# A change to a kernel

A Trainium2 kernel in raw Bass. Each change is traced through the code before it is run; then its result is given, and at the end why.

## The inputs

From the reference program:

~~~python
kernel_name = 'mk_adaln_d1_jaxref_r8_92bda3'
~~~

The reference program's inputs, by name, type and shape:

~~~text
L0_attn_x: float32 [4, 1024, 128]
L0_attn_Wq: float32 [128, 128]
L0_attn_Wk: float32 [128, 128]
L0_attn_Wv: float32 [128, 128]
L0_attn_Wo: float32 [128, 128]
L0_ffn_rw1: float32 [128, 128]
L0_ffn_rb1: float32 [128]
L0_ffn_rw2: float32 [128, 8]
L0_ffn_rb2: float32 [8]
L0_ffn_we1: float32 [8, 128, 512]
L0_ffn_be1: float32 [8, 512]
L0_ffn_we2: float32 [8, 512, 128]
L0_ffn_be2: float32 [8, 128]
L0_c: float32 [4, 128]
L0_wmod: float32 [128, 768]
~~~

## The kernel

This version passes the check below. Parts that the changes do not touch are left out, as marked.

~~~python
from contextlib import ExitStack
import concourse.bass as bass
import concourse.mybir as mybir
import numpy as np
F32 = mybir.dt.float32
BF16 = mybir.dt.bfloat16
I32 = mybir.dt.int32
ALU = mybir.AluOpType
ACT = mybir.ActivationFunctionType
AX = mybir.AxisListType
P = 128
B, S, D = 4, 1024, 128
HEADS, HD = 16, 8
NE, HID = 8, 512
NT = S // P
GH = 4
# ... lines 17 to 20 left out
BANK = 512
# ... lines 22 to 24 left out
ROW_TILE = P // 2
# ... lines 26 to 37 left out
SETS = 3
# ... lines 39 to 47 left out
WRING = 4
# ... lines 49 to 58 left out
class Count:
    def __init__(self):
        self.seen = 0
    def at(self, n):
        self.seen = max(self.seen, n)
        return n
    def more(self, n=1):
        return self.at(self.seen + n)
# ... lines 67 to 70 left out
def build(nc, t):
    with ExitStack() as ctx:
        def sb(name, shape, dt=F32):
            return ctx.enter_context(nc.sbuf_tensor(name, shape, dt))
        def scratch(name, shape, dt):
            return nc.dram_tensor(name, shape, dt, kind="Internal").ap()
        k = {
# ... lines 78 to 82 left out
            "mod": sb("mod", [P, B, 6, D]),
# ... lines 84 to 88 left out
            "before": sb("before", [P, P]),
# ... lines 90 to 93 left out
            "weights_in": ctx.enter_context(nc.semaphore("weights_in")),
        }
        k["routing"] = routing(nc, ctx, k)
        with ExitStack() as operands:
            for name in ("q_set", "k_set"):
                k[name] = [operands.enter_context(nc.sbuf_tensor(f"{name}{i}", [P, 2, S], BF16)) for i in range(SETS)]
            k["v_grp"] = [operands.enter_context(nc.sbuf_tensor(f"v_grp{i}", [P, NT, GH, 32], F32))
                          for i in range(2)]
            k["set_in"] = [operands.enter_context(nc.semaphore(f"set_in{i}")) for i in range(SETS)]
# ... lines 103 to 111 left out
MINUS_ONES = float(np.array([0xBF80BF80], np.uint32).view(np.float32)[0])
def load_set(sp, k, group):
    i = group % SETS
    for dst, src in ((k["q_set"][i], k["q_terms"]), (k["k_set"][i], k["k_terms"])):
        for r in range(2):
            row = ROW_TILE * r
            sp.dma_start(dst[row:row + TERM_ROWS, :, :],
                         src[:, group, r].rearrange("t f u n -> t f (u n)")).then_inc(k["set_in"][i], 16)
def stored_by(b, part):
    return 16 * 2 * b * sum(term[0] == part for term in TERMS)
def store_parts(sp, k, b):
    for part in range(3):
        for qk, name in enumerate(("q_terms", "k_terms")):
            terms = k[name].rearrange("t (b g) r f u n -> t b (g r f u) n", b=B)
            sp.wait_ge(k["part_ready"][part], 2 * b + qk + 1)
            for n, term in enumerate(TERMS):
                if term[qk] == part:
                    sp.dma_start(terms[n, b], k["parts"][qk][:, part, :]).then_inc(k["part_stored"][part], 16)
def prepare(nc, t, k):
    with ExitStack() as ctx:
        def sb(name, shape, dt=F32):
            return ctx.enter_context(nc.sbuf_tensor(name, shape, dt))
        def sem(name):
            return ctx.enter_context(nc.semaphore(name))
        c_t = sb("c_t", [P, B])
        silu_cb = sb("silu_cb", [P, B, P])
# ... lines 138 to 145 stand in the diff
        scale = sb("scale", [P, B, NT])
        shift = sb("shift", [P, B, NT])
        xn = sb("xn", [P, NT, D])
        xm = sb("xm", [P, NT, D])
        h = sb("h", [P, NT, D])
        h_t = sb("h_t1", [P, S])
        rot = [sb(f"rot{i}", [P, S]) for i in range(2)]
        rest = [sb(f"rest{i}", [P, S]) for i in range(2)]
        parts, part_ready, part_stored = k["parts"], k["part_ready"], k["part_stored"]
        ps = [ctx.enter_context(nc.psum_tensor(f"prep{i}", [P, 2 * BANK], F32)) for i in range(4)]
        ps_t, ps_q, ps_k, ps_v = ps
        c_in, wmod_in, weights_in, rope_in = sem("c_in"), sem("wmod_in"), sem("qkv_weights_in"), sem("rope_in")
        first_x_in = [sem(f"first_x_in{half}") for half in range(2)]
        x_in = [sem(f"x_in{b}") for b in range(1, B)]
# ... lines 160 to 166 stand in the diff
        mod_ready = sem("mod_ready")
# ... lines 168 to 180 stand in the diff
        @block.sync
# ... lines 182 to 202 stand in the diff
            pool.memset(k["rsqrt_exp"][:], -0.5).then_inc(ident_zeroed, 1)
            pool.memset(k["ident"][:], 0.0).then_inc(ident_zeroed, 1)
            pool.memset(k["ident16"][:], 0.0).then_inc(ident_zeroed, 1)
            pool.wait_ge(ident_zeroed, 3)
            for m in ("ident", "ident16"):
                pool.affine_select(out=k[m][:], in_=k[m][:], compare_op=ALU.not_equal, fill=1.0, base=0,
                                   pattern=[[-1, P]], channel_multiplier=1).then_inc(ident_ready, 1)
# ... lines 210 to 232 stand in the diff
        @block.scalar
        def _(act):
            act.dma_start(c_t[:], t["c_t"]).then_inc(c_in, 16)
            act.dma_start(wmod[:], t["wmod"]).then_inc(wmod_in, 16)
            act.wait_ge(c_in, 16)
            act.activation(silu_cb[:], c_t[:].unsqueeze(2).to_broadcast([P, B, P]), ACT.Silu).then_inc(silu_cb_ready, 1)
            mod = k["mod"][:].rearrange("p b s d -> p (b s d)")
            def copy_mod(b):
                act.wait_ge(mod_ps_ready, b + 1)
# ... lines 242 to 276 stand in the diff
        def _(dve):
            own = Count()
            def link(ins):
                ins.then_inc(dve_done, 1)
                dve.wait_ge(dve_done, own.more())
            def norm_variance(b):
                for half in range(2):
                    if b == 0:
                        dve.wait_ge(first_x_in[half], 16)
                    elif half == 0:
                        dve.wait_ge(x_in[b - 1], 16)
                    for i in range(half * NT // 2, (half + 1) * NT // 2):
                        dve.bn_stats(stats[:, b, i, :], k["x"][:, b, i, :]).then_inc(dve_done, 1)
                dve.wait_ge(dve_done, own.more(NT))
                for i in range(NT):
                    dve.bn_aggr(mean_var[:, b, i, :], stats[:, b, i, :]).then_inc(dve_done, 1)
                dve.wait_ge(dve_done, own.more(NT))
                dve.tensor_scalar(var_eps[:, b], mean_var[:, b, :, 1], EPS, None, ALU.add).then_inc(var_ready, 1)
            def norm_shift(b):
# ... lines 296 to 321 stand in the diff
                    dve.wait_ge(qk_ps_ready, 2 * b + qk + 1)
                    dve.tensor_tensor(rot[qk][:], ps[1 + qk][:], rope[:], ALU.mult).then_inc(rot_ready, 1)
                for qk in range(2):
# ... lines 325 to 350 stand in the diff
            pe.wait_ge(wmod_in, 16)
            for b in range(B):
                for half in range(2):
                    ins = pe.matmul(ps[b][:, half * BANK:half * BANK + 3 * D], silu_cb[:, b, :],
                                    wmod[:, half * 3 * D:(half + 1) * 3 * D], start=True, stop=True)
                ins.then_inc(mod_ps_ready, 1)
            pe.wait_ge(ident_ready, 2)
# ... lines 358 to 364 stand in the diff
                        pe.wait_ge(mod_copied, 2)
                    for i in range(n * NT // 2, (n + 1) * NT // 2):
                        ins = pe.transpose(ps_t[:, i * P:(i + 1) * P], h[:, i, :], k["ident"][:])
                    ins.then_inc(h_t_ps_ready, 1)
                for qk, w in enumerate((wq, wk)):
                    if b:
                        pe.wait_ge(rot_ready, 2 * (b - 1) + qk + 1)
                    else:
                        pe.wait_ge(mod_copied, 2 * (qk + 2))
                    for c in range(2):
                        pe.wait_ge(h_t_ready, 2 * b + c + 1)
                        ins = pe.matmul(ps[1 + qk][:, c * BANK:(c + 1) * BANK], w[:], h_t[:, c * BANK:(c + 1) * BANK],
                                        start=True, stop=True)
                    ins.then_inc(qk_ps_ready, 1)
# ... lines 379 to 382 left out
                for i in range(NT):
                    ins = pe.matmul(ps_v[:, i * P:(i + 1) * P], h_t[:, i * P:(i + 1) * P], wv[:],
                                    start=True, stop=True)
                ins.then_inc(v_ps_ready, 1)
# ... lines 387 to 405 left out
def score_slots():
# ... lines 407 to 414 left out
    return {what: n for n, what in enumerate(order)}
# ... lines 416 to 422 left out
def attend(nc, t, k):
    with ExitStack() as ctx:
        def sb(name, shape, dt=F32):
            return ctx.enter_context(nc.sbuf_tensor(name, shape, dt))
        def psum(name, shape, dt=F32):
            return ctx.enter_context(nc.psum_tensor(name, shape, dt))
        def sem(name):
            return ctx.enter_context(nc.semaphore(name))
        q_set, k_set, set_in, v_grp = (k[name] for name in ("q_set", "k_set", "set_in", "v_grp"))
        probs = sb("probs", [P, RING, GH, BANK])
# ... lines 433 to 437 left out
        ctx_t = [sb(f"ctx_t{i}", [P, BANK]) for i in range(2)]
        turned = [sb(f"turned{i}", [P, BANK]) for i in range(2)]
        inv_sum = [sb(f"inv_sum{i}", [P, 4 * GH]) for i in range(2)]
        ps_max = [psum(f"ps_max{i}", [P, 2 * BANK]) for i in range(2)]
        ps_scores = [psum(f"ps_scores{i}", [P, BANK]) for i in range(BANKS_S)]
        ps_ctx = psum("ps_ctx", [P, BANK])
        rows_in = [sem(f"rows_in{i}") for i in range(SETS)]
# ... lines 445 to 461 left out
        def _(sp):
            def negated_rows(h):
                g, c = h // 2, h % 2
                sp.wait_ge(slot_taken, SLOT["negated", h] + 1)
                for head in range(GH):
                    row = ROW_TILE * (head % 2) + TERM_ROWS
                    sp.dma_start(q_set[g % SETS][row:row + 3, head // 2, c * BANK:(c + 1) * BANK],
                                 max_rows[h % 2][head * 3 * HT:(head + 1) * 3 * HT, :]
                                 ).then_inc(rows_in[g % SETS], 16)
# ... lines 471 to 474 left out
            def load_weights():
                w_all, w_down = k["w_all"], k["w_down"]
                sp.dma_start(w_all[:, :, W_UP:W_B1], t["we1"].rearrange("e d h -> d e h")).then_inc(k["weights_in"], 16)
                sp.dma_start(w_all[:, :, W_B1:W_B2], t["be1"]).then_inc(k["weights_in"], 16)
                for e in range(NE):
                    sp.dma_start(w_all[:, e, W_B2:W_END],
# ... lines 481 to 486 stand in the diff
            per_group = 9
            negated_rows(1)
            for g in range(1, NG):
                clear_slots((g - 1) * per_group, per_group)
                if g == 8:
                    load_weights()
                for c in range(2):
                    negated_rows(2 * g + c)
                    if c or g + SETS - 1 >= NG:
                        continue
                    sp.wait_ge(set_used, g)
                    load_set(sp, k, g + SETS - 1)
        @block.gpsimd
        def _(pool):
            def fill(g):
                if g >= 2:
                    pool.wait_ge(v_used, g - 1)
                pool.tensor_copy(v_grp[g % 2][:, :, :, 0:HD].rearrange("p t h f -> p (t h) f"),
                                 k["v"][:, g].rearrange("p t (h f) -> p (t h) f", h=GH)).then_inc(v_ready, 1)
            def norm_ctx(chunk):
# ... lines 507 to 510 left out
                pool.tensor_tensor(out, view[:, :, :, 0:HD],
                                   inv_sum[chunk % 2][:].rearrange("p (t h) -> p t h", h=GH).unsqueeze(3)
                                   .to_broadcast([P, 4, GH, HD]), ALU.mult).then_inc(r.ctx_ready, 1)
            def split_max(h):
# ... lines 515 to 517 left out
                pool.wait_ge(max_step, max_steps.more())
                pool.tensor_tensor(max_rest[:], top[:], out[:, :, 0, :], ALU.subtract).then_inc(max_step, 1)
                pool.wait_ge(max_step, max_steps.more())
                pool.tensor_copy(out[:, :, 1, :], max_rest[:]).then_inc(max_step, 1)
                pool.wait_ge(max_step, max_steps.more())
                pool.tensor_tensor(out[:, :, 2, :], max_rest[:], out[:, :, 1, :],
                                   ALU.subtract).then_inc(max_parts_ready, 1)
            def step(s):
# ... lines 526 to 533 left out
                if 0 <= b < EARLY:
                    if n == 10:
                        pool.wait_ge(slot_taken, SLOT["proj1", b] + 1)
                        rows.gate(b)
                        rows.residual(b)
                    if n == 17:
                        route.scale(b)
                        rows.norm(b, 0)
                        rows.norm(b, 1)
                    if n == 20:
                        rows.modulate(b)
                        rows.shift(b)
                    if n == 26:
                        rows.update(b)
                    for half in range(2):
                        if n == ROUTE_AT[f"router{half}"] + 1:
                            pool.wait_ge(slot_taken, SLOT[f"router{half}", b] + 1)
                            route.silu(half)
# ... lines 552 to 554 left out
                    if n == 47:
                        if b == 0:
                            pool.wait_ge(k["slots_cleared"], 16 * CLEARS)
                        route.destinations(b, 0)
                        route.scatter(b, 0, range(NT))
                        places.weights(b)
                    if n == 52:
                        route.destinations(b, 1)
                        route.scatter(b, 1, range(NT))
            for g in range(2):
                fill(g)
            route = route_on_pool(pool, k, r)
            rows = route_rows(pool, k, r, r.pool_step, r.pool_steps, 4)
            places = route_places(pool, k, r, r.pool_step, r.pool_steps)
# ... lines 569 to 574 stand in the diff
        @block.tensor
        def _(pe):
            def max_scores(n):
                g, u, tile, c = n // UNITS, n // 2 % 2, n % UNITS // 4, n % 2
                if n % UNITS == 0:
                    pe.wait_ge(set_in[g % SETS], 16 * LOADS * (g // SETS + 1))
                if n >= 2:
                    pe.wait_ge(max_taken, n - 1)
                for r in range(2):
                    rows = slice(ROW_TILE * r, ROW_TILE * r + TERM_ROWS)
                    ins = pe.matmul(ps_max[n % 2][:, r * BANK:(r + 1) * BANK],
                                    q_set[g % SETS][rows, u, tile * P:(tile + 1) * P],
                                    k_set[g % SETS][rows, u, c * BANK:(c + 1) * BANK],
                                    start=True, stop=True)
                ins.then_inc(max_scores_ready, 1)
# ... lines 590 to 594 left out
            def scores(s, place):
                head, g, c, tile = place, s // STEPS, s // NT % 2, s % NT
                if s % NT == 0 and place == 0:
                    pe.wait_ge(rows_in[g % SETS], 16 * GH * (2 * (g // SETS) + c + 1))
                bank = bank_of((s, place))
                r, u = head % 2, head // 2
                operand = slice(ROW_TILE * r, ROW_TILE * r + SCORE_ROWS)
                pe.matmul(bank[:], k_set[g % SETS][operand, u, tile * P:(tile + 1) * P],
                          q_set[g % SETS][operand, u, c * BANK:(c + 1) * BANK],
                          start=True, stop=True).then_inc(slot_ready, 1)
            def add_ctx(s):
# ... lines 606 to 611 left out
                for head in range(GH):
                    ins = pe.matmul(ps_ctx[32 * head:32 * head + 32, :], v_grp[g % 2][:, tile, head, :],
                                    probs[:, s % RING, head, :], start=tile == 0, stop=tile == NT - 1)
                    if head == 0 and s % STEPS == STEPS - 1:
                        ins.then_inc(set_used, 1)
                    if head == 0 and s % STEPS == 0 and s:
                        ins.then_inc(v_used, 1)
                ins.then_inc(ctx_added, 1)
# ... lines 620 to 625 left out
            def turn_ctx(chunk):
                bank = bank_of(("turned", chunk))
                pe.wait_ge(ctx_t_ready, chunk + 1)
                for i in range(4):
                    ins = pe.transpose(bank[:, i * P:(i + 1) * P], ctx_t[chunk % 2][:, i * P:(i + 1) * P],
                                       k["ident"][:])
                ins.then_inc(slot_ready, 1)
            def step(s):
# ... lines 634 to 645 left out
                for what, n in beside(s):
                    if what == "negated":
                        turn_negated(n)
                    elif what == "turned":
# ... lines 650 to 652 left out
            route = route_on_pe(pe, k, r)
            def route_slot(what, b):
                if what == "ctx0":
                    pe.wait_ge(r.ctx_ready, CHUNKS // B * (b + 1))
                if what in ("turn0", "turn1"):
                    pe.wait_ge(r.h_ready, b + 1)
# ... lines 659 to 664 left out
                route.run(what, b, bank_of((what, b))).then_inc(slot_ready, 1)
# ... lines 666 to 677 left out
        def _(act):
            def exp(s, place):
# ... lines 680 to 683 left out
                act.activation(probs[:, s % RING, place, :], ps_scores[n % BANKS_S][:], ACT.Exp,
                               scale=float(HD) ** -0.5).then_inc(slot_taken, 1)
            def copy_ctx(chunk):
                act.wait_ge(ctx_added, NT * (chunk + 1))
                act.copy(ctx_t[chunk % 2][:], ps_ctx[:]).then_inc(ctx_t_ready, 1)
            def copy_turned(chunk):
# ... lines 690 to 693 left out
                act.copy(turned[chunk % 2][:], ps_scores[n % BANKS_S][:]).then_inc(slot_taken, 1)
            def copy_negated(h):
                n = SLOT["negated", h]
                act.wait_ge(slot_ready, n + 1)
                if h >= 2:
                    act.wait_ge(rows_in[(h - 2) // 2 % SETS], 16 * GH * (2 * ((h - 2) // 2 // SETS) + h % 2 + 1))
# ... lines 700 to 721 left out
            route = route_on_act(act, k, r, own_silu=False)
            def route_slot(what, b):
# ... lines 724 to 731 left out
                route.take(what, ps_scores[n % BANKS_S]).then_inc(slot_taken, 1)
# ... lines 733 to 740 left out
        def _(dve):
# ... lines 742 to 783 left out
            route = route_on_dve(dve, k, r)
# ... lines 785 to 798 left out
def routing(nc, ctx, k):
    def sb(name, shape, dt=F32):
        return ctx.enter_context(nc.sbuf_tensor(name, shape, dt))
    def sem(name):
        return ctx.enter_context(nc.semaphore(name))
    r = Routing()
    r.wo, r.rw1, r.rw2, r.rb1, r.rb2, r.before = (k[name] for name in ("wo", "rw1", "rw2", "rb1", "rb2", "before"))
    r.h = sb("h2", [P, NT, SLOT_W])
    r.stats, r.mean_var = sb("stats2", [P, NT, 6]), sb("mean_var2", [P, NT, 2])
    r.var_eps, r.scale = sb("var_eps2", [P, NT]), sb("scale2", [P, NT])
# ... lines 809 to 821 left out
    r.both = sb("both", [P, PAD + NT, NE])
# ... lines 823 to 845 left out
    r.h_ready = sem("h2_ready")
# ... lines 847 to 853 left out
    r.pool_step, r.pool_steps = sem("route_pool_step"), Count()
# ... lines 855 to 858 left out
def route_buffers(r, sb, suffix, ctx_t=None, attn=None):
    r.ctx_t = sb(f"route_ctx_t{suffix}", [P, S]) if ctx_t is None else ctx_t
    r.attn = sb(f"route_attn{suffix}", [P, NT, D]) if attn is None else attn
    r.gated = sb(f"route_gated{suffix}", [P, NT, D])
    r.xn = sb(f"route_xn{suffix}", [P, NT, D])
    r.h_t, r.router_act = sb(f"route_h_t{suffix}", [P, S]), sb(f"router_act{suffix}", [P, S])
    r.router_in = r.gated[:].rearrange("p t d -> p (t d)")
# ... lines 866 to 868 left out
def route_rows(eng, k, r, step, steps, parts):
    def mod(b, i, at):
        return k["mod"][:, b, i, :].unsqueeze(1).to_broadcast([P, at.stop - at.start, D])
    def by_parts(op):
# ... lines 873 to 875 left out
        eng.wait_ge(step, steps.more(parts))
    def gate(b):
        by_parts(lambda at: eng.tensor_tensor(r.gated[:, at], r.attn[:, at], mod(b, 2, at), ALU.mult))
    def residual(b):
        by_parts(lambda at: eng.tensor_tensor(k["x"][:, b, at], k["x"][:, b, at], r.gated[:, at], ALU.add))
        eng.sem_inc(r.x1_ready, 1)
    def norm(b, half):
        if half == 0:
            eng.wait_ge(r.scale_ready, b + 1)
        for i in range(half * NT // 2, (half + 1) * NT // 2):
            eng.tensor_scalar(r.xn[:, i, :], k["x"][:, b, i, :], r.mean_var[:, i, 0:1], r.scale[:, i:i + 1],
                              ALU.subtract, ALU.mult).then_inc(step, 1)
        eng.wait_ge(step, steps.more(NT // 2))
    def modulate(b):
        by_parts(lambda at: eng.tensor_tensor(r.xn[:, at], r.xn[:, at], mod(b, 4, at), ALU.mult))
    def shift(b):
        if b:
            eng.wait_ge(r.scattered, scattered_by(b - 1, 1))
        by_parts(lambda at: eng.tensor_tensor(r.h[:, at, 0:D], r.xn[:, at], mod(b, 3, at), ALU.add))
        eng.sem_inc(r.h_ready, 1)
    def update(b):
        by_parts(lambda at: eng.tensor_tensor(r.gated[:, at], r.h[:, at, 0:D], mod(b, 5, at), ALU.mult))
        by_parts(lambda at: eng.tensor_tensor(k["x"][:, b, at], k["x"][:, b, at], r.gated[:, at], ALU.add))
        eng.sem_inc(r.x2_ready, 1)
    rows = Steps()
    rows.gate = gate
    rows.residual = residual
    rows.norm = norm
    rows.modulate = modulate
    rows.shift = shift
    rows.update = update
    return rows
def route_on_pool(pool, k, r):
    def tables():
# ... lines 910 to 918 left out
        pool.tensor_scalar(r.rb1_half[:], r.rb1[:], 0.5, None, ALU.mult).then_inc(r.tables_ready, 1)
        pool.wait_ge(r.tables_ready, 10)
        for e in range(NE):
            pool.memset(r.order[:, e:e + 1], float(NE - e)).then_inc(r.tables_ready, 1)
            pool.memset(r.lower[:, e, 0:max(e, 1)], float(e > 0)).then_inc(r.tables_ready, 1)
            for stage in range(2):
                for slot in (r.first_slot, r.next_slot):
                    pool.memset(slot[stage][:, e:e + 1],
                                float(P * (FIRST_ROOM[stage] + ROOM[stage] * e))).then_inc(r.tables_ready, 1)
# ... lines 928 to 933 stand in the diff
    def destinations(b, n):
        if n == 0:
            pool.wait_ge(r.slot_ready, b + 1)
        if b or n:
            pool.wait_ge(r.scattered, scattered_by(b, n - 1))
        pool.tensor_scalar(r.h[:].bitcast(I32)[:, :, D], r.token[:], float(S * (B * n + b)), None, ALU.add).then_inc(r.destined, 1)
# ... lines 940 to 944 left out
    def silu(half):
        for i in range(2):
            at = slice(half * BANK + i * BANK // 2, half * BANK + (i + 1) * BANK // 2)
            pool.tensor_tensor(r.router_act[:, at], r.router_act[:, at], r.router_in[:, at],
                               ALU.mult).then_inc(r.pool_step, 1)
        pool.wait_ge(r.pool_step, r.pool_steps.more(2))
        for i in range(2):
            at = slice(half * BANK + i * BANK // 2, half * BANK + (i + 1) * BANK // 2)
            pool.tensor_tensor(r.router_act[:, at], r.router_act[:, at], r.router_in[:, at],
                               ALU.add).then_inc(r.act_ready, 1)
# ... lines 955 to 960 stand in the diff
    return steps
def route_on_act(act, k, r, own_silu):
    to = {"ctx": r.ctx_t, "turn": r.h_t}
    def take(what, bank):
        if what == "counts":
            return act.copy(r.counted[:].rearrange("p k t e -> p (k t e)"), bank[:, 0:2 * (PAD + NT) * NE])
        half = int(what[-1])
        columns = slice(half * BANK, (half + 1) * BANK)
        tiles = slice(half * NT // 2, (half + 1) * NT // 2)
        if what[:-1] == "logits":
            return act.activation(r.logit_in[:, tiles].rearrange("p t e -> p (t e)"), bank[:, 0:NT // 2 * NE],
                                  ACT.Copy, scale=1.0 if own_silu else 0.5)
        if what[:-1] == "router":
            if own_silu:
                return act.activation(r.router_act[:, columns], bank[:], ACT.Silu, bias=r.rb1[:])
            act.activation(r.router_act[:, columns], bank[:], ACT.Tanh, bias=r.rb1_half[:], scale=0.5)
            return act.activation(r.router_in[:, columns], bank[:], ACT.Identity, bias=r.rb1[:])
        if what[:-1] == "proj":
            return act.copy(r.attn[:, tiles, :], bank[:].rearrange("p (t d) -> p t d", d=D))
        return act.copy(to[what[:-1]][:, columns], bank[:])
    def tanh(b):
        act.wait_ge(r.gap_ready, b + 1)
        act.activation(r.tanh_gap[:], r.gap[:], ACT.Tanh, scale=0.5).then_inc(r.tanh_ready, 1)
    steps = Steps()
    steps.take = take
    steps.tanh = tanh
    return steps
def route_places(eng, k, r, step, steps):
    wide = [P, NT, NE]
    def link(ins):
        ins.then_inc(step, 1)
        eng.wait_ge(step, steps.more())
    def total(out, of, f4, f2):
        link(eng.tensor_tensor(f4, of[..., 0:4], of[..., 4:8], ALU.add))
        link(eng.tensor_tensor(f2, f4[..., 0:2], f4[..., 2:4], ALU.add))
        link(eng.tensor_tensor(out, f2[..., 0], f2[..., 1], ALU.add))
    def slots(b, stage):
        room = r.next_slot[stage]
        before, of, back = r.counted[:, 0, PAD:], r.counted[:, 1], 1
        for run in r.run:
            link(eng.tensor_tensor(run[:, PAD:], of[:, PAD:], of[:, PAD - back:PAD + NT - back], ALU.add))
            of, back = run[:], 2 * back
        link(eng.tensor_tensor(r.place_in[:], before, of[:, PAD - 1:PAD + NT - 1], ALU.add))
        link(eng.tensor_tensor(r.place_all[:], r.place_in[:], room[:].unsqueeze(1).to_broadcast(wide), ALU.add))
        eng.tensor_tensor(room[:], room[:], of[:, PAD + NT - 1], ALU.add).then_inc(step, 1)
        for n in range(2):
            eng.tensor_tensor(r.place_of[:, n], r.chosen[:, n], r.place_all[:], ALU.mult).then_inc(step, 1)
        eng.wait_ge(step, steps.more(3))
# ... lines 1009 to 1011 left out
    def weights(b):
        eng.wait_ge(r.tanh_ready, b + 1)
        eng.tensor_scalar(r.weight[:, b, 0, :], r.tanh_gap[:], 0.5, 0.5, ALU.mult, ALU.add).then_inc(step, 1)
        eng.tensor_scalar(r.weight[:, b, 1, :], r.tanh_gap[:], -0.5, 0.5, ALU.mult, ALU.add).then_inc(step, 1)
        eng.wait_ge(step, steps.more(2))
# ... lines 1017 to 1020 left out
def route_on_dve(dve, k, r):
    step, steps = r.dve_step, r.dve_steps
    def link(ins):
        ins.then_inc(step, 1)
        dve.wait_ge(step, steps.more())
    def stats(b, tile):
# ... lines 1027 to 1029 left out
        steps.more()
    def variance(b):
        dve.wait_ge(step, steps.seen)
        for i in range(NT):
            dve.bn_aggr(r.mean_var[:, i, :], r.stats[:, i, :]).then_inc(step, 1)
        dve.wait_ge(step, steps.more(NT))
        dve.tensor_scalar(r.var_eps[:], r.mean_var[:, :, 1], EPS, None, ALU.add).then_inc(r.var_ready, 1)
    wide = [P, NT, NE]
    def over_e(v):
        return v[:].unsqueeze(2).to_broadcast(wide)
    def add_bias():
        link(dve.tensor_tensor(r.logit[:], r.logit_in[:], r.rb2[:].unsqueeze(1).to_broadcast(wide), ALU.add))
    def top(n):
        of = r.logit if n == 0 else r.left
        link(dve.tensor_reduce(r.top[n][:], of[:], axis=AX.X, op=ALU.max))
        link(dve.tensor_tensor(r.cand[0][:], of[:], over_e(r.top[n]), ALU.is_equal))
    def first_of(n):
        link(dve.tensor_tensor(r.cand[1][:], r.cand[0][:], r.order[:].unsqueeze(1).to_broadcast(wide), ALU.mult))
# ... lines 1048 to 1053 left out
    def both():
        dve.tensor_tensor(r.both[:, PAD:, :], r.chosen[:, 0], r.chosen[:, 1], ALU.add).then_inc(r.both_ready, 1)
# ... lines 1056 to 1068 left out
    def tiles(stage):
        n, at = TILES[stage], sum(TILES[:stage])
# ... lines 1071 to 1079 left out
        dve.tensor_tensor(r.end[:], r.start[:], r.tiles_f[:], ALU.add).then_inc(step, 1)
        dve.tensor_scalar(r.skip[:], r.tiles_f[:], -1.0, float(ROOM[stage]), ALU.mult, ALU.add).then_inc(step, 1)
        dve.wait_ge(step, steps.more(2))
        link(dve.tensor_tensor(r.ended[:, 0:n], r.end[:].unsqueeze(1).to_broadcast(wide), number, ALU.is_le))
        dve.tensor_reduce(r.expert_f[:, 0:n], r.ended[:, 0:n], axis=AX.X, op=ALU.add).then_inc(step, 1)
        dve.tensor_tensor(r.skipped[:, 0:n], r.ended[:, 0:n], r.skip[:].unsqueeze(1).to_broadcast(wide),
                          ALU.mult).then_inc(step, 1)
        dve.wait_ge(step, steps.more(2))
# ... lines 1088 to 1100 left out
def route_on_pe(pe, k, r):
# ... lines 1102 to 1105 left out
    def run(what, b, bank):
# ... lines 1107 to 1111 left out
        half = int(what[-1])
        if what[:-1] == "logits":
            for i in range(NT // 2):
                tile = half * NT // 2 + i
                ins = pe.matmul(bank[:, i * NE:(i + 1) * NE], r.router_act[:, tile * P:(tile + 1) * P], r.rw2[:],
# ... lines 1117 to 1120 left out
        for i in range(NT // 2):
            tile = half * NT // 2 + i
            out = bank[:, i * P:(i + 1) * P]
            if what[:-1] == "ctx":
                ins = pe.transpose(out, k["ctx"][:, b % 2, tile, :], k["ident"][:])
            elif what[:-1] == "turn":
                ins = pe.transpose(out, r.h[:, tile, 0:D], k["ident"][:])
            else:
                ins = pe.matmul(out, r.ctx_t[:, tile * P:(tile + 1) * P], r.wo[:], start=True, stop=True)
        return ins
    steps = Steps()
    steps.source = source
    steps.run = run
# ... lines 1134 to 1137 left out
def mix(nc, t, k):
    with ExitStack() as ctx:
        def sb(name, shape, dt=F32):
            return ctx.enter_context(nc.sbuf_tensor(name, shape, dt))
        def psum(name, shape, dt=F32):
            return ctx.enter_context(nc.psum_tensor(name, shape, dt))
        def sem(name):
            return ctx.enter_context(nc.semaphore(name))
# ... lines 1146 to 1152 left out
        ps_t = [psum(f"ps_slots_t{i}", [P, BANK]) for i in range(2)]
# ... lines 1154 to 1222 left out
        def _(pool):
            route = route_on_pool(pool, k, r)
# ... lines 1225 to 1240 left out
            for half in range(2):
# ... lines 1242 to 1246 left out
                pool.tensor_tensor(second, second, gated_weight[1][:, part], ALU.mult).then_inc(second_ready, 1)
        @block.scalar
        def _(act):
            route = route_on_act(act, k, r, own_silu=True)
            def turned_rows(n):
                act.wait_ge(slots_turned, n + 1)
                act.copy(slots_t[n % 2][:], ps_t[n % 2][:, 0:P]).then_inc(slots_t_ready, 1)
            def hidden(n):
                act.wait_ge(up_ready, n + 1)
                for c in range(HC):
                    ins = act.activation(hid[n % 2][:, c, :], ps_up[n % 2][:, c * P:(c + 1) * P], ACT.Silu,
                                         bias=w_tile[n % WRING][:, W_B1 + c:W_B1 + c + 1])
                ins.then_inc(hid_ready, 1)
# ... lines 1260 to 1262 left out
            for n in range(ALL_TILES):
# ... lines 1264 to 1267 left out
                for what in route_in_mix(n):
                    act.wait_ge(route_ready, ROUTE.index(what) + 1)
                    route.take(what, ps_r[ROUTE.index(what) % ROUTE_BANKS]).then_inc(route_taken, 1)
# ... lines 1271 to 1273 left out
        def _(dve):
            route = route_on_dve(dve, k, r)
# ... lines 1276 to 1283 left out
            def add_bias(n):
# ... lines 1285 to 1287 left out
                dve.tensor_tensor(y[n % YRING][:], ps_down[n % 2][:, 0:D], w_tile[n % WRING][:, W_B2:W_END],
                                  ALU.add).then_inc(y_ready, 1)
            def link(ins):
                ins.then_inc(combine_step, 1)
                dve.wait_ge(combine_step, combine_steps.more())
# ... lines 1293 to 1302 left out
            def gate_sum(b, part):
                tiles = rows[b % EARLY][0][:, part]
                gate = k["mod"][:, b, 5, :].unsqueeze(1).to_broadcast([P, part.stop - part.start, D])
                link(dve.tensor_tensor(tiles, tiles, gate, ALU.mult))
            def add_to_x(b, part, halves):
                if part.start == 0:
                    dve.wait_ge(r.x2_ready, b + 1)
                dve.tensor_tensor(k["x"][:, b, part], k["x"][:, b, part], rows[b % EARLY][0][:, part],
                                  ALU.add).then_inc(out_ready, halves)
            def gate_weight(n):
                if n == 0:
                    dve.wait_ge(out_ready, 2 * 2)
                dve.tensor_tensor(gated_weight[n][:], k["mod"][:, LATE, 5, :].unsqueeze(1).to_broadcast([P, NT, D]),
                                  r.weight[:, LATE, n].unsqueeze(2).to_broadcast([P, NT, D]),
                                  ALU.mult).then_inc(gated_ready, 1)
            def add_late(half):
# ... lines 1319 to 1328 left out
                dve.tensor_tensor(x, x, second, ALU.add).then_inc(out_ready, 1)
# ... lines 1330 to 1396 left out
        def _(pe):
            route = route_on_pe(pe, k, r)
            def turn_slots(n):
                pe.wait_ge(slots_loaded[n % QRING], 16 * (n // QRING + 1))
                pe.transpose(ps_t[n % 2][:, 0:P], slots_in[n % QRING][:, 0:D], k["ident"][:]).then_inc(slots_turned, 1)
            def up(n):
                pe.wait_ge(w_ready, n + 1)
                pe.wait_ge(slots_t_ready, n + 1)
                for c in range(HC):
                    ins = pe.matmul(ps_up[n % 2][:, c * P:(c + 1) * P], w_tile[n % WRING][:, c * P:(c + 1) * P],
                                    slots_t[n % 2][:], start=True, stop=True)
                ins.then_inc(up_ready, 1)
            def down(n):
# ... lines 1410 to 1413 left out
                for c in range(HC):
                    ins = pe.matmul(ps_down[n % 2][:, 0:D], hid[n % 2][:, c, :], w_down[:, e, c, :],
                                    start=c == 0, stop=c == HC - 1)
                ins.then_inc(down_ready, 1)
            def route_bank(what):
# ... lines 1419 to 1421 left out
                if what in ("turn0", "turn1"):
                    pe.wait_ge(r.h_ready, LATE + 1)
# ... lines 1424 to 1427 left out
                route.run(what, LATE, ps_r[n % ROUTE_BANKS]).then_inc(route_ready, 1)
# ... lines 1429 to 1477 left out
~~~

## The check

Each version is built for the chip and then run in the instruction-level simulator with its race detector on. The run must end, and the outputs must be finite and agree with the reference within bounds. A version can fail by a data race, a semaphore race, a deadlock, NaN or inf, wrong values, a read of memory that it has not written, or a refusal by the build. The simulator fills memory that was never written with NaN and refuses most reads of bytes that still belong to an earlier tile. The race detector takes semaphore waits and drains, with what follows from them, as order. Queue order serves between TensorE's matmuls and transposes, except in the row-tile case below; on another engine it does not order a compute instruction's write after an earlier compute instruction's read, whatever the distance. It also counts as data races, when nothing orders them, two engines on one PSUM bank and 32-partition quadrant, reads included; two matmuls from different row tiles of one tiling mode into one bank and quadrant; and two Pool instructions in which different Q7 cores both read or both write the same 16 partitions, the cores being counted from each operand's start partition. A wait on an engine's compute instruction covers its earlier compute instructions. Most reads of SBUF or PSUM bytes last written under another tensor's name are refused, padding included.

## Change 1, to the kernel above

~~~diff
--- before.py
+++ after.py
@@ -138,8 +138,6 @@
         wmod = sb("wmod", [P, 6 * D])
         wq, wk, wv = sb("wq", [P, D]), sb("wk", [P, D]), sb("wv", [P, D])
         rope = sb("rope", [P, S])
-        g_sign = sb("g_sign", [P, B * 2, D])
-        g_size = sb("g_size", [P, B * 2, D])
         stats = sb("stats", [P, B, NT, 6])
         mean_var = sb("mean_var", [P, B, NT, 2])
         var_eps = sb("var_eps", [P, B, NT])
@@ -160,7 +158,7 @@
         later_consts_in = sem("later_consts_in")
         ident_zeroed, ident_ready = sem("ident_zeroed"), sem("ident_ready")
         zeros_ready = sem("zeros_ready")
-        constants_ready = sem("constants_ready")
+        ones_set = sem("ones_set")
         silu_cb_ready = sem("silu_cb_ready")
         mod_ps_ready = sem("mod_ps_ready")
         mod_copied = sem("mod_copied")
@@ -168,13 +166,15 @@
         dve_done = sem("prep_dve_done")
         var_ready, scale_ready, shift_ready = sem("var_ready"), sem("scale_ready"), sem("shift_ready")
         xn_ready = sem("xn_ready")
-        xm_ready = sem("xm_ready")
-        h_ready = sem("h_ready")
+        xm_ready, first_xm_ready = sem("xm_ready"), sem("first_xm_ready")
+        h_ready, first_h_ready = sem("h_ready"), sem("first_h_ready")
         h_t_ps_ready, h_t_ready = sem("h_t_ps_ready"), sem("h_t_ready")
         qk_ps_ready, v_ps_ready, v_taken = sem("qk_ps_ready"), sem("v_ps_ready"), sem("v_taken")
         rot_ready, rest_ready = sem("rot_ready"), sem("rest_ready")
         block = ctx.enter_context(nc.Block())
         HALF = [slice(0, NT // 2), slice(NT // 2, NT)]
+        def by_pool(b, n):
+            return 2 * b + n if b else 1
         x_rows = t["x"].rearrange("b (t p) d -> p b t d", p=P)
         later_loads = [(k["wo"], t["wo_t"]), (k["rw1"], t["rw1"]), (k["rw2"], t["rw2"]), (k["rb1"], t["rb1"]),
                        (k["rb2"], t["rb2"].to_broadcast([P, NE])), (k["before"], t["before"])]
@@ -182,21 +182,22 @@
         def _(sp):
             for n, half in enumerate(HALF):
                 sp.dma_start(k["x"][:, 0, half], x_rows[:, 0, half]).then_inc(first_x_in[n], 16)
+            sp.dma_start(k["x"][:, 1], x_rows[:, 1]).then_inc(x_in[0], 16)
             for dst, src in ((wq, t["wq_t"]), (wk, t["wk_t"]), (wv, t["wv_t"])):
                 sp.dma_start(dst[:], src).then_inc(weights_in, 16)
-            sp.dma_start(k["x"][:, 1], x_rows[:, 1]).then_inc(x_in[0], 16)
+            sp.dma_start(k["x"][:, 2], x_rows[:, 2]).then_inc(x_in[1], 16)
             sp.dma_start(rope[:], t["rope"]).then_inc(rope_in, 16)
-            for b in range(2, B):
-                sp.dma_start(k["x"][:, b], x_rows[:, b]).then_inc(x_in[b - 1], 16)
+            sp.dma_start(k["x"][:, 3], x_rows[:, 3]).then_inc(x_in[2], 16)
             for dst, src in later_loads:
                 sp.dma_start(dst[:], src).then_inc(later_consts_in, 16)
             store_parts(sp, k, 0)
             for part in range(3):
                 sp.wait_ge(part_stored[part], stored_by(1, part))
-            for g in range(SETS):
-                load_set(sp, k, g)
-            for b in range(1, B):
-                store_parts(sp, k, b)
+            load_set(sp, k, 0)
+            store_parts(sp, k, 1)
+            store_parts(sp, k, 2)
+            load_set(sp, k, 1)
+            store_parts(sp, k, 3)
             sp.wait_ge(later_consts_in, 16 * len(later_loads))
         @block.gpsimd
         def _(pool):
@@ -210,23 +211,37 @@
             def norm_scale(b):
                 pool.wait_ge(var_ready, b + 1)
                 pool.tensor_tensor(scale[:, b], var_eps[:, b], k["rsqrt_exp"][:], ALU.pow).then_inc(scale_ready, 1)
-            def modulate(b):
+            def modulate(b, halves):
                 shape = [P, NT // 2, D]
                 pool.wait_ge(mod_ready, b + 1)
-                for n, half in enumerate(HALF):
+                for n in halves:
+                    half = HALF[n]
                     pool.wait_ge(xn_ready, 2 * b + n + 1)
                     pool.tensor_tensor(xm[:, half], xn[:, half], k["mod"][:, b, 1, :].unsqueeze(1).to_broadcast(shape),
                                        ALU.mult).then_inc(xm_ready, 1)
-                    pool.wait_ge(xm_ready, 2 * b + n + 1)
+                    pool.wait_ge(xm_ready, by_pool(b, n))
                     if b:
                         pool.wait_ge(h_t_ps_ready, 2 * b - 1 + n)
                     pool.tensor_tensor(h[:, half], xm[:, half], k["mod"][:, b, 0, :].unsqueeze(1).to_broadcast(shape),
                                        ALU.add).then_inc(h_ready, 1)
-            pool.memset(k["v_grp"][0][:], 0.0).then_inc(zeros_ready, 1)
-            pool.memset(k["v_grp"][1][:], 0.0).then_inc(zeros_ready, 1)
-            for b in range(B):
-                norm_scale(b)
-                modulate(b)
+            def minus_ones(i):
+                for r in range(2):
+                    pool.memset(k["k_set"][i][ROW_TILE * r + 32:ROW_TILE * (r + 1), :, :].bitcast(F32),
+                                MINUS_ONES).then_inc(ones_set, 1)
+                    pool.wait_ge(ones_set, 2 * i + r + 1)
+            for i in range(2):
+                pool.memset(k["v_grp"][i][:], 0.0).then_inc(zeros_ready, 1)
+            pool.wait_ge(zeros_ready, 2)
+            minus_ones(0)
+            minus_ones(1)
+            norm_scale(0)
+            norm_scale(1)
+            modulate(0, (0,))
+            norm_scale(2)
+            modulate(1, (0, 1))
+            norm_scale(3)
+            modulate(2, (0, 1))
+            modulate(3, (0, 1))
             pool.memset(k["zero_rows"][:], 0.0).then_inc(ident_zeroed, 1)
             pool.wait_ge(ident_zeroed, 4)
             pool.memset(k["zero_rows"][:].rearrange("p (r w) -> p r w", w=SLOT_W).bitcast(I32)[:, :, D:], NOWHERE)
@@ -242,35 +257,44 @@
                 for half in range(2):
                     at = (2 * b + half) * 3 * D
                     act.copy(mod[:, at:at + 3 * D], ps[b][:, half * BANK:half * BANK + 3 * D]).then_inc(mod_copied, 1)
-            def norm_rows(b):
+            def norm_rows(b, n):
                 act.wait_ge(shift_ready, b + 1)
-                for n in range(2):
-                    if b:
-                        act.wait_ge(xm_ready, 2 * (b - 1) + n + 1)
-                    for i in range(n * NT // 2, (n + 1) * NT // 2):
-                        ins = act.activation(xn[:, i, :], k["x"][:, b, i, :], ACT.Identity,
-                                             bias=shift[:, b, i:i + 1], scale=scale[:, b, i:i + 1])
-                    ins.then_inc(xn_ready, 1)
+                if b == 1 and n == 1:
+                    act.wait_ge(first_xm_ready, 1)
+                elif b:
+                    act.wait_ge(xm_ready, by_pool(b - 1, n))
+                for i in range(n * NT // 2, (n + 1) * NT // 2):
+                    ins = act.activation(xn[:, i, :], k["x"][:, b, i, :], ACT.Identity,
+                                         bias=shift[:, b, i:i + 1], scale=scale[:, b, i:i + 1])
+                ins.then_inc(xn_ready, 1)
+            def turned_rows(b, c):
+                if b:
+                    act.wait_ge(v_ps_ready, b)
+                act.wait_ge(h_t_ps_ready, 2 * b + c + 1)
+                act.copy(h_t[:, c * BANK:(c + 1) * BANK],
+                         ps_t[:, c * BANK:(c + 1) * BANK]).then_inc(h_t_ready, 1)
             copy_mod(0)
-            norm_rows(0)
+            norm_rows(0, 0)
+            norm_rows(0, 1)
             for b in range(1, B):
                 copy_mod(b)
+            for c in range(2):
+                turned_rows(0, c)
+                norm_rows(1, c)
             v_of = k["v"].rearrange("p (b g) t f -> p b g t f", b=B)
             for b in range(B):
-                if b:
-                    act.wait_ge(v_ps_ready, b)
-                for c in range(2):
-                    act.wait_ge(h_t_ps_ready, 2 * b + c + 1)
-                    act.copy(h_t[:, c * BANK:(c + 1) * BANK],
-                             ps_t[:, c * BANK:(c + 1) * BANK]).then_inc(h_t_ready, 1)
-                if b + 1 < B:
-                    norm_rows(b + 1)
+                if b + 2 < B:
+                    norm_rows(b + 2, 0)
+                    norm_rows(b + 2, 1)
                 for part, (made, whole) in enumerate(((rot_ready, rot), (rest_ready, rest))):
                     if b:
                         act.wait_ge(part_stored[part], stored_by(b, part))
                     for qk in range(2):
                         act.wait_ge(made, 2 * b + qk + 1)
                         act.copy(parts[qk][:, part, :], whole[qk][:]).then_inc(part_ready[part], 1)
+                if b + 1 < B:
+                    turned_rows(b + 1, 0)
+                    turned_rows(b + 1, 1)
                 act.wait_ge(v_ps_ready, b + 1)
                 act.copy(v_of[:, b], ps_v[:].rearrange("p (t g f) -> p g t f", t=NT, g=GROUPS)).then_inc(v_taken, 1)
         @block.vector
@@ -296,26 +320,32 @@
                 dve.wait_ge(scale_ready, b + 1)
                 dve.scalar_tensor_tensor(out=shift[:, b], in0=mean_var[:, b, :, 0], scalar=-1.0, in1=scale[:, b],
                                          op0=ALU.mult, op1=ALU.mult).then_inc(shift_ready, 1)
-            def minus_ones(i):
-                for r in range(2):
-                    dve.memset(k["k_set"][i][ROW_TILE * r + 32:ROW_TILE * (r + 1), :, :].bitcast(F32), MINUS_ONES)
             norm_variance(0)
-            minus_ones(0)
+            norm_variance(1)
             trio = k["mod"][:].rearrange("p b (u s) d -> p b u s d", u=2)
             dve.wait_ge(mod_copied, 1)
-            dve.tensor_scalar(trio[:, 0, 0, 1, :], trio[:, 0, 0, 1, :], 1.0, None, ALU.add).then_inc(mod_ready, 1)
+            link(dve.tensor_scalar(trio[:, 0, 0, 1, :], trio[:, 0, 0, 1, :], 1.0, None, ALU.add))
+            dve.sem_inc(mod_ready, 1)
             norm_shift(0)
-            minus_ones(1)
             dve.wait_ge(zeros_ready, 2)
             for i in range(2):
                 dve.memset(k["v_grp"][i][:, :, :, HD:HD + 1], 1.0)
-            norm_variance(1)
+            norm_variance(2)
+            norm_shift(1)
+            shape = [P, NT // 2, D]
+            dve.wait_ge(xn_ready, 2)
+            link(dve.tensor_tensor(xm[:, HALF[1]], xn[:, HALF[1]], k["mod"][:, 0, 1, :].unsqueeze(1).to_broadcast(shape),
+                                   ALU.mult))
+            dve.sem_inc(first_xm_ready, 1)
+            dve.tensor_tensor(h[:, HALF[1]], xm[:, HALF[1]], k["mod"][:, 0, 0, :].unsqueeze(1).to_broadcast(shape),
+                              ALU.add).then_inc(first_h_ready, 1)
             dve.wait_ge(mod_copied, 2 * B)
-            dve.tensor_scalar(trio[:, 1:, 0, 1, :], trio[:, 1:, 0, 1, :], 1.0, None, ALU.add).then_inc(dve_done, 1)
-            dve.wait_ge(dve_done, own.more())
+            link(dve.tensor_scalar(trio[:, 1:, 0, 1, :], trio[:, 1:, 0, 1, :], 1.0, None, ALU.add))
             dve.sem_inc(mod_ready, B - 1)
-            norm_shift(1)
-            minus_ones(2)
+            norm_shift(2)
+            for r in range(2):
+                dve.memset(k["k_set"][2][ROW_TILE * r + 32:ROW_TILE * (r + 1), :, :].bitcast(F32), MINUS_ONES)
+            norm_variance(3)
             dve.wait_ge(rope_in, 16)
             for b in range(B):
                 for qk in range(2):
@@ -325,26 +355,14 @@
                     dve.wait_ge(part_ready[0], 2 * b + qk + 1)
                     dve.tensor_tensor(rest[qk][:], rot[qk][:], parts[qk][:, 0, :],
                                       ALU.subtract).then_inc(rest_ready, 1)
-                if b + 2 < B:
-                    norm_variance(b + 2)
-                if b:
+                if b == 0:
+                    norm_shift(3)
+                else:
                     dve.wait_ge(part_stored[2], stored_by(b, 2))
                 for qk in range(2):
                     dve.wait_ge(part_ready[1], 2 * b + qk + 1)
                     dve.tensor_tensor(parts[qk][:, 2, :], rest[qk][:], parts[qk][:, 1, :],
                                       ALU.subtract).then_inc(part_ready[2], 1)
-                if b + 2 < B:
-                    norm_shift(b + 2)
-                if b == 0:
-                    gate = k["mod"][:].rearrange("p b (u s) d -> p (b u) s d", u=2)[:, :, 2, :]
-                    one_c = trio[:, :, 1, 1, :]
-                    dve.tensor_scalar(one_c, one_c, 1.0, None, ALU.add)
-                    link(dve.tensor_scalar(g_sign[:], gate, 0.0, 2.0, ALU.is_ge, ALU.mult))
-                    link(dve.scalar_tensor_tensor(out=g_size[:], in0=gate, scalar=-1.0, in1=gate, op0=ALU.mult,
-                                                  op1=ALU.max))
-                    link(dve.tensor_scalar(g_size[:], g_size[:], 0.25, None, ALU.max))
-                    dve.scalar_tensor_tensor(out=gate, in0=g_sign[:], scalar=-1.0, in1=g_size[:], op0=ALU.add,
-                                             op1=ALU.mult)
         @block.tensor
         def _(pe):
             pe.wait_ge(silu_cb_ready, 1)
@@ -358,7 +376,10 @@
             pe.wait_ge(weights_in, 16 * 3)
             for b in range(B):
                 for n in range(2):
-                    pe.wait_ge(h_ready, 2 * b + n + 1)
+                    if b == 0 and n == 1:
+                        pe.wait_ge(first_h_ready, 1)
+                    else:
+                        pe.wait_ge(h_ready, by_pool(b, n))
                     if b:
                         pe.wait_ge(h_t_ready, 2 * (b - 1) + n + 1)
                     else:
@@ -481,6 +502,7 @@
                                  t["be2"][e:e + 1, :].to_broadcast([P, D])).then_inc(k["weights_in"], 16)
                     sp.dma_start(w_down[:, e],
                                  t["we2"][e].rearrange("(c p) d -> p c d", p=P)).then_inc(k["weights_in"], 16)
+            load_set(sp, k, 2)
             negated_rows(0)
             for part in range(3):
                 sp.wait_ge(k["part_stored"][part], stored_by(B, part))
@@ -569,6 +591,7 @@
             route.tables()
             split_max(0)
             split_max(1)
+            route.gates(k["mod"])
             for s in range(ALL_STEPS):
                 step(s)
             norm_ctx(CHUNKS - 1)
@@ -928,6 +951,20 @@
         for n in range(max(TILES)):
             pool.memset(r.tile_no[:, n, :], float(n)).then_inc(r.tables_ready, 1)
         pool.wait_ge(r.tables_ready, r.TABLES)
+    def gates(mod):
+        gate = mod[:].rearrange("p b (u s) d -> p (b u) s d", u=2)[:, :, 2, :]
+        at_least, at_most, sign = r.gated, r.xn, r.h_t[:].rearrange("p (t d) -> p t d", d=D)
+        def link(ins):
+            ins.then_inc(r.pool_step, 1)
+            pool.wait_ge(r.pool_step, r.pool_steps.more())
+        for out, bound, sign_op in ((at_least, (0.25, ALU.max), ALU.is_ge), (at_most, (-0.25, ALU.min), ALU.is_lt)):
+            pool.tensor_scalar(out[:], gate, bound[0], None, bound[1]).then_inc(r.pool_step, 1)
+            pool.tensor_scalar(sign, gate, 0.0, None, sign_op).then_inc(r.pool_step, 1)
+            pool.wait_ge(r.pool_step, r.pool_steps.more(2))
+            link(pool.tensor_tensor(out[:], out[:], sign, ALU.mult))
+        link(pool.tensor_tensor(gate, at_least[:], at_most[:], ALU.add))
+        one_c = mod[:].rearrange("p b (u s) d -> p b u s d", u=2)[:, :, 1, 1, :]
+        link(pool.tensor_scalar(one_c, one_c, 1.0, None, ALU.add))
     def scale(b):
         pool.wait_ge(r.var_ready, b + 1)
         pool.tensor_tensor(r.scale[:], r.var_eps[:], k["rsqrt_exp"][:], ALU.pow).then_inc(r.scale_ready, 1)
@@ -955,6 +992,7 @@
     steps = Steps()
     steps.silu = silu
     steps.tables = tables
+    steps.gates = gates
     steps.scale = scale
     steps.destinations = destinations
     steps.scatter = scatter
~~~

### Trace

1. The hunks in order.
- Buffers: `g_sign` and `g_size` go (8 KiB per partition freed).
- Semaphores: `constants_ready` becomes `ones_set`; `first_xm_ready` and `first_h_ready` are new; helper `by_pool(b, n)`.
- SP in prepare: x loads reordered; `load_set` 0 and 1 are spread among `store_parts` 1 to 3; set 2 moves away.
- Pool: `modulate` takes a list of halves, `minus_ones` 0 and 1 arrive, `norm_scale` runs ahead.
- Act: `norm_rows(b, n)` and `turned_rows(b, c)` in a new order.
- DVE: batch 0's second half of `xm` and `h`, a memset of `k_set[2]`, variance and shift moved; gate arithmetic removed.
- PE: waits on `first_h_ready` or `by_pool`.
- attend: SP issues `load_set(sp, k, 2)` first; Pool runs `route.gates(k["mod"])` before its steps.
- `route_on_pool`: `gates` uses `r.gated`, `r.xn`, `r.h_t`, `r.pool_step`.

2. Counts of `xm_ready` and `h_ready`. Pool increments each once for batch 0, giving 1, then b=1 gives 2, 3; b=2 gives 4, 5; b=3 gives 6, 7. `by_pool` returns 1; 2, 3; 4, 5; 6, 7. Pool's own wait after each `xm` write therefore names exactly that write. PE for b=1 waits 2 and 3, for b=3 waits 6 and 7. `xn_ready` is still 2b+n+1, since Act issues (0,0), (0,1), (1,0), (1,1), (2,0) and so on.

3. Does anything order the split of batch 0 against batch 1 in `xn[HALF1]`? Act's `norm_rows(1, 1)` overwrites it and waits `first_xm_ready` 1, raised after `link` has waited on the DVE multiply. For n=0 it waits `xm_ready` 1, Pool's reader. Both reads are covered.

4. `xm[HALF1]`: Pool at b=1, n=1 overwrites bytes that DVE reads in its `h` addition. `first_xm_ready` covers only the multiply, so the addition needs another edge. Pool first waits `mod_ready` 2. DVE raises that with `dve.sem_inc(mod_ready, B - 1)` only after `link(...)` waited on a `tensor_scalar` queued behind the addition, and that wait covers earlier DVE instructions. A second path exists: `xn_ready` 4 follows `turned_rows(0, 1)`, hence `h_t_ps_ready` 2, hence PE's `first_h_ready`. Ordered.

5. `h[HALF1]`: DVE writes, PE reads after `pe.wait_ge(first_h_ready, 1)`, Pool overwrites for b=1 after `h_t_ps_ready >= 2*1-1+1 = 2`. For half 0 the wait is 1. Inside DVE, the multiply reads mod row 1 after its +1 was linked, and the addition reads mod row 0, which lies in the columns covered by `mod_copied` 1. The addition reads `xm` after the link. No stale scalar or tile.

6. Deadlock, first trips. DVE: variance 0 and 1, `mod_copied` 1, shift 0 (`scale_ready` 1), `zeros_ready` 2, variance 2, shift 1 (`scale_ready` 2), `xn_ready` 2. Pool issues `norm_scale(0)` and `norm_scale(1)` before any modulate, needing `var_ready` 2, already given. Act's two `norm_rows(0, .)` need `shift_ready` 1. DVE then waits `mod_copied` 8; Act's `copy_mod(1..3)` follow directly and need only the mod matmuls at the head of PE's queue. Shift 2 needs `norm_scale(2)`, which sits behind `modulate(0, (0,))`, needing `mod_ready` 1 and `xn_ready` 1. Progress holds.

7. Middle trip. Act: `turned_rows(0, 0)`, `norm_rows(1, 0)` (`shift_ready` 2, `xm_ready` 1), then c=1. Then `norm_rows(2, .)` needs `shift_ready` 3, given before the DVE rope loop, and `xm_ready` 2 and 3 from `modulate(1)`, which needs `xn_ready` 3, 4 and `h_t_ps_ready` 1. DVE's `norm_shift(3)` needs `scale_ready` 4, behind `modulate(1)` only, with `var_ready` 4 given before the loop. Is Act waiting for shift 3 while DVE waits for Act? DVE reaches shift 3 after `part_ready[0]` 1, 2, which Act gives at b=0; Act wants `shift_ready` 4 only at b=1. No cycle.

8. Act's `turned_rows(b + 1, .)` now stands before the v copy of b. It waits `v_ps_ready` b+1, which covers PE's reads of `h_t` for b. PE's transposes for b+1 precede its qk and v matmuls of b+1, so a v matmul held for the ps_v bank cannot block them. They need `h_t_ready` 2b+n+1, already given, and `h_ready`, whose `xn` was made one trip earlier. At b=2, `norm_rows(4)` is skipped and batch 3's transposes need `h_ready` 6, 7 from `xn_ready` 7, 8 issued at b=1. Lines 379 to 382, where the v wait stands, are left out. The transposes of half 1 fill the second bank of `ps_t` while Act copies the first, and reuse waits `h_t_ready`: no bank collision.

9. Removed DVE work may have supplied waits. `rest[qk]` is read by the part 2 subtraction at b-1 and rewritten at b; the queue does not order write after read. Before the rewrite DVE waits `part_ready[0]` 2b+qk+1; Act raises it after `made` = `rot_ready` 2b+qk+1, a DVE instruction behind those subtractions. Covered transitively. `rot[qk]`'s earlier reader is covered by `part_ready[1]`, raised after `rest_ready`.

10. Pool memsets on `k_set[0]` and `[1]` start at partitions 32 and 96, so core 0 serves 32-47, unlike the full-height memsets. The Trainium skill's GPSIMD page says consecutive Pool instructions are not a barrier between cores. `pool.wait_ge(zeros_ready, 2)` stands before and `pool.wait_ge(ones_set, 2 * i + r + 1)` after each, with values 1, 2, 3, 4. The bf16 `[32, 2, 1024]` slice bitcast to fp32 is contiguous and even.

11. Those memsets against `load_set`, which overlaps rows from 32 if TERM_ROWS exceeds 32: SP has waited `part_ready[0]`, reached through Act and DVE, and DVE waited `scale_ready` 1, a Pool instruction after the memsets. `k_set[2]` is memset by DVE before any `rot_ready`, so SP's same wait covers it even for the load in attend.

12. DRAM reads: groups 0, 1, 2 belong to batch 0 (four groups per batch). SP waits `part_stored[part] >= stored_by(1, part)` for every part before `load_set(sp, k, 0)`, and the later stores write other batches. Could SP starve something by its order? Its stores keep batch order, and the loads add no waits. `set_in[2]` still receives its complete set of loads before the threshold at g=2; `load_set(3)` comes later and uses index 0.

13. x loads: `x_in[0..2]` each get one DMA, with batches 1, 2, 3; `weights_in` is waited at its full 48.

14. `gates`. For gate at or above 0: max(gate, 0.25)·1 + min(gate, -0.25)·0 gives max(gate, 0.25). Below 0: 0 + min(gate, -0.25). The old form, (±1)·max(|gate|, 0.25), is identical. Shape `[P, 8, 128]` matches `r.gated`, `r.xn` and the `(t d)` view of `r.h_t`. Counts: 2, 3, 5, 6, 7, 8, each waited, through the same `r.pool_steps` that later steps continue. `sign` is rewritten only after the linked product. Both arrays are written before being read. All operands are SBUF and start at partition 0.

15. Other users of those scratch tiles: Act writes `r.h_t` at turn slots after `r.h_ready`, and `router_in` later, both behind Pool. `rows.gate` and `rows.modulate` read mod on Pool after the waits. `gate_sum` and `gate_weight` read it in mix; `rows.gate(b)` signals `x1_ready` through `residual`. The DVE lines 742 to 783 in attend are left out; the printed readers of rows 2, 4 and 5 are behind the change. In prepare only rows 0 and 1 are read.

16. Weighing: no fault found. The riskiest new access is Pool's write of `xm[HALF1]` for batch 1 against DVE's reading addition; it closes by `link` before `dve.sem_inc(mod_ready, B - 1)` and Pool's `pool.wait_ge(mod_ready, b + 1)`. Residual risk lies in left-out lines. The forecast is a pass.

Verdict before the run: it passes the check (chance of passing: 86 in 100).

### Result

The version passed the check. It also gave the right result on a Trainium2 chip.

## Why change 1 passed

A near version failed with a data race:

~~~text
RaceCondition: Serialization hazard (Pool instruction with Q7 core 2 writing SBUF partitions 32-47 then Pool instruction with Q7 core 0 writing SBUF partitions 32-47): the earlier instruction is Pool instruction #12 and engine Pool is only synchronized with Pool instructions through #7 when the current instruction issues; two Q7 cores both reading, or both writing, the same 16 SBUF partitions at the same time can corrupt data and hang the Pool engine (seen on trn2 hardware). Make the Pool engine wait for the earlier instruction's completion before it issues the current one.
Earlier instruction:
[cut]
~~~

From that version to this one:

~~~diff
--- before.py
+++ after.py
@@ -159,5 +159,5 @@
         ident_zeroed, ident_ready = sem("ident_zeroed"), sem("ident_ready")
         zeros_ready = sem("zeros_ready")
-        constants_ready = sem("constants_ready")
+        ones_set = sem("ones_set")
         silu_cb_ready = sem("silu_cb_ready")
         mod_ps_ready = sem("mod_ps_ready")
@@ -227,7 +227,10 @@
             def minus_ones(i):
                 for r in range(2):
-                    pool.memset(k["k_set"][i][ROW_TILE * r + 32:ROW_TILE * (r + 1), :, :].bitcast(F32), MINUS_ONES)
+                    pool.memset(k["k_set"][i][ROW_TILE * r + 32:ROW_TILE * (r + 1), :, :].bitcast(F32),
+                                MINUS_ONES).then_inc(ones_set, 1)
+                    pool.wait_ge(ones_set, 2 * i + r + 1)
             for i in range(2):
                 pool.memset(k["v_grp"][i][:], 0.0).then_inc(zeros_ready, 1)
+            pool.wait_ge(zeros_ready, 2)
             minus_ones(0)
             minus_ones(1)
@@ -240,5 +243,4 @@
             modulate(2, (0, 1))
             modulate(3, (0, 1))
-            minus_ones(2)
             pool.memset(k["zero_rows"][:], 0.0).then_inc(ident_zeroed, 1)
             pool.wait_ge(ident_zeroed, 4)
@@ -342,4 +344,6 @@
             dve.sem_inc(mod_ready, B - 1)
             norm_shift(2)
+            for r in range(2):
+                dve.memset(k["k_set"][2][ROW_TILE * r + 32:ROW_TILE * (r + 1), :, :].bitcast(F32), MINUS_ONES)
             norm_variance(3)
             dve.wait_ge(rope_in, 16)
~~~

The easiest place to break was Pool's `minus_ones`. The `v_grp` memsets start at partition 0, so Q7 core 2 writes partitions 32-47. The `k_set` memset with r = 0 starts at partition 32, so core 0 writes the same partitions.

Rule, from the message: two Pool instructions in which different cores write the same 16 partitions need a completion wait between them. The skill's GPSIMD page agrees that consecutive Pool instructions are no barrier between cores.

`pool.wait_ge(zeros_ready, 2)` supplies that wait here. Each `k_set` memset then increments `ones_set` and is waited at 1, 2, 3, 4. The fills at 32-63 and 96-127 share no partitions, so these waits matter for the full-height Pool instructions that follow, from `norm_scale(0)` on.

The near version had neither wait. Its message names core 2 then core 0 on 32-47, with Pool synchronised only through #7 and the earlier instruction #12. No tensor is named; the pair is likely the last `v_grp` memset and the first `k_set` memset. It also ran `minus_ones(2)` on Pool after `modulate(3, (0, 1))`, whose last addition is a full-height write, with no printed wait between that addition and the fill. This version moves that fill to DVE; the hazard of that place alone was not run.

The trace in hindsight. The forecast was right. Step 10 decided it: starts 32 and 96 against full-height memsets, closed by `zeros_ready` 2 and `ones_set` 1 to 4.

Step 7 is false in "behind `modulate(1)` only": `norm_scale(3)` also sits behind `norm_scale(2)` and `modulate(0, (0,))`. Its finding of no cycle stands.

Step 16 ranked the `xm[HALF1]` reuse as riskiest; the near run broke at step 10's place.

Steps 8 and 15 leaned on left-out lines: the wait before the v matmuls, and the DVE part of attend. The pass settles both doubts for the simulator, and the correct chip run showed no harm.

To carry over. When fills of a partition sub-range move to Pool, count the Q7 cores from each operand's start partition and check for a completion wait between Pool instructions whose starts differ and whose partitions overlap.
